# A change to a kernel

A Trainium2 kernel in raw Bass. Each change is traced through the code before it is run; then its result is given, and at the end why.

## The inputs

From the reference program:

~~~python
kernel_name = 'mk_flamingo_gated_d1_seqx_r4_f5d297'
~~~

The reference program's inputs, by name, type and shape:

~~~text
x: float32 [4, 512, 512]
ctx_512: float32 [4, 512, 128]
g_xattn: float32 [1]
g_ffn: float32 [1]
L0_xattn_W: float32 [1, 256]
L0_xattn_b: float32 [1]
L0_ffn_w1: float32 [1408, 512]
L0_ffn_w2: float32 [1408, 512]
L0_ffn_w3: float32 [512, 1408]
~~~

## The kernel

This version passes the check below. Parts that the changes do not touch are left out, as marked.

~~~python
import math
from contextlib import ExitStack
import concourse.bass as bass
from concourse import mybir
ALU = mybir.AluOpType
ACT = mybir.ActivationFunctionType
F32 = mybir.dt.float32
F16 = mybir.dt.float16
AX_X = mybir.AxisListType.X
P = 128
BANK = 512
LN_EPS = 1e-5
# ... lines 13 to 17 left out
def flamingo_gated_ffn(nc, x, ctx_in, g_xattn, g_ffn, W, b, w1, w2, w3, out):
    B, N, D = x.shape
# ... lines 20 to 24 left out
    KH = H // P
# ... lines 26 to 33 left out
    w_t = [w1.rearrange("(t p) d -> p t d", p=P), w2.rearrange("(t p) d -> p t d", p=P),
           w3.rearrange("(t p) h -> p t h", p=P)]
    UNITS = [(0, 1), (1, 2), (2, 4), (4, 6), (6, 8), (8, 10), (10, 12), (12, 14), (14, 16)]
    UNIT = [u for u, (lo, hi) in enumerate(UNITS) for _ in range(lo, hi)]
# ... lines 38 to 48 left out
    SGROUP = [n for n, (lo, hi) in enumerate(SGROUPS) for _ in range(lo, hi)]
    MGROUPS = [(0, 4), (4, 8), (8, 12), (12, 16)]
    MGROUP = [n for n, (lo, hi) in enumerate(MGROUPS) for _ in range(lo, hi)]
    HGROUP = [n for n, (lo, hi) in enumerate(HGROUPS) for _ in range(lo, hi)]
# ... lines 53 to 55 left out
    PIECES = [[(0, 3), (3, 6), (6, 9), (9, 11)], [(0, 3), (3, 6), (6, 9), (9, 11)],
# ... lines 57 to 81 left out
    with es:
# ... lines 83 to 87 left out
        ident32 = sb("ident32", [P, P])
# ... lines 89 to 111 left out
        raw = [raw_room[:, :].rearrange("p (t d) -> p t d", d=D), raw2[:, 0:KH * D].rearrange("p (t d) -> p t d", d=D),
# ... lines 113 to 162 left out
        ps = es.enter_context(nc.psum_tensor("ps", [P, 8 * BANK], F32))
        ps_gate = ps[:, 0:3 * BANK]
        ps_up = ps[:, 3 * BANK:6 * BANK]
        ps_y = [ps[:, 6 * BANK:7 * BANK], ps[:, 7 * BANK:8 * BANK]]
        ps_w16 = [ps[:, (3 + i) * BANK:(4 + i) * BANK].bitcast(F16) for i in range(3)]
        ps_rows = [ps[:, i * BANK:(i + 1) * BANK] for i in range(6)]
        ps_last = [ps_y[(T - 1) % 2][:, 0:HALF], ps[:, 0:HALF]]
        ps_x16 = ps_y[0].bitcast(F16)[:, BANK:2 * BANK]
# ... lines 171 to 186 left out
        w_in = [[sem(f"w_in{w}_{i}") for i in range(4)] for w in range(3)]
        consts = sem("consts")
        spread_ps = sem("spread_ps")
# ... lines 190 to 266 left out
        def _(sp):
            def load_x(i):
                sp.dma_start(c_all[:, i, 0:D], x_t[i]).then_inc(x_in[i], 16)
            def load_w(w, k):
                lo, hi = PIECES[w][k]
                sp.dma_start(raw[w][:, lo:hi, :], w_t[w][:, lo:hi, :]).then_inc(w_in[w][k], 16)
            def load_ctx(n):
                if n == B - 1:
                    sp.wait_ge(w_q_pool, count(CONV_POOL, 2, 0))
                sp.dma_start(ctx_sb[n], ctx_t[n]).then_inc(ctx_ld[n], 16)
# ... lines 277 to 282 left out
            def turn_w3(r):
                sp.wait_ge(w3_clip, r + 1)
                sp.dma_start_transpose(w3T[:, r, :, :], w3q[:, r, :]).then_inc(w3_in[r], 16)
            def turn_x(i):
                sp.wait_ge(xq_done, i + 1)
                if i >= XT:
                    sp.wait_ge(up_ps, i - XT + 1)
                sp.dma_start_transpose(xqT[:, i % XT, :, :], xq[:, i % XQ, :]).then_inc(xT_in[i % XQ], 16)
            def turn_h(t):
                if t == T - 1:
                    sp.wait_ge(hq_last, 1)
                else:
                    sp.wait_ge(hq_done, t + 1)
                if t == 0:
                    sp.wait_ge(wT_ps, NG)
                if t == 2:
                    sp.wait_ge(s_summed, len(LATE))
                if t >= HT:
                    sp.wait_ge(y_ps, t - HT + 1)
                sp.dma_start_transpose(hqT[:, t % HT, :, :], hq[:, t % HQ, :]).then_inc(hT_in[t % HQ], 16)
            def store(t):
                sp.wait_ge(out_done[t % OUTS], t // OUTS + 1)
                sp.dma_start(out_t[t], out_ring[:, t % OUTS, :]).then_inc(out_st[t % OUTS], 16)
            def store_half(n):
                t = T - 1
                c = slice(n * HALF, (n + 1) * HALF)
                sp.wait_ge(out_done[t % OUTS], t // OUTS + 1 + n)
                sp.dma_start(out_t[t][:, c], out_ring[:, t % OUTS, c]).then_inc(out_st[t % OUTS], 16)
            load_ctx(0)
            load_x(0)
            load_w(0, 0)
            load_w(0, 1)
            load_w(0, 2)
            load_w(0, 3)
            load_x(1)
            load_ctx(1)
            load_w(1, 0)
            load_w(1, 1)
            load_w(1, 2)
            load_w(1, 3)
            load_x(2)
            load_x(3)
            load_w(2, 0)
            load_w(2, 1)
            load_w(2, 2)
            load_w(2, 3)
            load_x(4)
            load_x(5)
            load_w_wide()
            load_ctx(2)
            load_x(6)
            load_x(7)
            load_x(8)
# ... lines 336 to 394 stand in the diff
            store_half(0)
            store_half(1)
            for s in range(OUTS):
                sp.wait_ge(out_st[s], 16 * (len(range(s, T, OUTS)) + ((T - 1) % OUTS == s)))
        @block.gpsimd
        def _(pool):
            g = nc.gpsimd
            chain = [0]
            def link(ins):
                chain[0] += 1
                ins.then_inc(smalls_p, 1)
                pool.wait_ge(smalls_p, chain[0])
            g.memset(ones[:, :], 1.0).then_inc(consts, 1)
            link(g.memset(ident32[:, :], 0.0))
            g.affine_select(out=ident32[:, :], in_=ident32[:, :], compare_op=ALU.not_equal, fill=1.0,
                            base=0, pattern=[[-1, P]], channel_multiplier=1).then_inc(consts, 1)
            link(g.memset(ident16[:, :], 0.0))
            g.affine_select(out=ident16[:, :], in_=ident16[:, :], compare_op=ALU.not_equal, fill=1.0,
                            base=0, pattern=[[-1, P]], channel_multiplier=1).then_inc(consts, 1)
# ... lines 414 to 416 left out
            def hidden_floors():
                pool.wait_ge(wT_ps, NG)
                g.memset(hid[:, :, H:H + 1], H_FLOOR)
                g.memset(hid[:, :, H + 1:H + 2], H_EPS).then_inc(floors, 1)
# ... lines 421 to 430 left out
            def mean_x(n):
                lo, hi = MGROUPS[n]
                c = slice(lo, hi)
                pool.wait_ge(stats1, hi)
                pool.wait_ge(th_negs, n + 1)
                g.tensor_tensor(x1_mean[:, c], ln1[:, c, 0], th_neg[:, c], ALU.subtract).then_inc(x_means, 1)
            def affine_x(i):
                pool.wait_ge(icepts, UNIT[i] + 1)
                g.tensor_scalar(c_all[:, i, 0:D], c_all[:, i, 0:D], slope[:, i:i + 1], icept[:, i:i + 1], ALU.mult,
                                ALU.add).then_inc(affine_pool, 1)
            def step_x(u):
                lo, hi = UNITS[u]
                c = slice(lo, hi)
                pool.wait_ge(x_sq_done, hi)
                pool.wait_ge(x_topped, u + 1)
                link(g.tensor_tensor(rnorm[:, c], x1_sq[:, c], minus_half[:, 0:hi - lo], ALU.pow))
                g.tensor_tensor(x_step[:, 0, c], x_top[:, c], rnorm[:, c], ALU.mult).then_inc(x_stepped, 1)
            def dequant_gate(u):
                lo, hi = UNITS[u]
                pool.wait_ge(w_factored, 1)
                pool.wait_ge(x_stepped, u + 1)
                g.tensor_scalar(deq[:, 0, lo:hi], x_step[:, 0, lo:hi], w_deq[:, 0, :], None, ALU.mult).then_inc(dequants, 1)
            def dequant_up(u):
                lo, hi = UNITS[u]
                pool.wait_ge(w_factored, 2)
                pool.wait_ge(x_stepped, u + 1)
                g.tensor_scalar(deq[:, 1, lo:hi], x_step[:, 0, lo:hi], w_deq[:, 1, :], None,
                                ALU.mult).then_inc(dequant_up_0, 1)
            def dequant_x(u):
                lo, hi = UNITS[u]
                pool.wait_ge(w_factored, 2)
                pool.wait_ge(x_stepped, u + 1)
                g.tensor_tensor(deq[:, :, lo:hi], x_step[:, :, lo:hi].broadcast_to([P, 2, hi - lo]),
                                w_deq[:, :, :].broadcast_to([P, 2, hi - lo]), ALU.mult).then_inc(dequants, 1)
            def quant_x(i):
# ... lines 466 to 472 left out
            def add_mean(i):
                pool.wait_ge(xq_done, i + 1)
                pool.wait_ge(x_sq_done, i + 1)
                pool.wait_ge(x_topped, UNIT[i] + 1)
                pool.wait_ge(x_means, MGROUP[i] + 1)
                g.tensor_scalar(c_all[:, i, 0:D], c_all[:, i, 0:D], x1_mean[:, i:i + 1], 1.0, ALU.add,
                                ALU.mult).then_inc(x1_done, 1)
            def conv_rows(u):
                lo, hi = ROWS[u]
                pool.wait_ge(w_scaled, 1)
                g.tensor_scalar(w1q[:, lo - RAW:hi - RAW, :], raw[0][:, lo:hi, :], w_scale[:, 0:1], 1.0, ALU.mult,
                                ALU.mult).then_inc(w1_q, 1)
            def conv_w(w, n):
                pool.wait_ge(w_scaled, w + 1)
                if w < 2:
                    lo, hi = GROUPS[n]
                    g.tensor_scalar(w2q[:, lo:hi, :], raw[w][:, lo:hi, :], w_scale[:, w:w + 1], 1.0, ALU.mult,
                                    ALU.mult).then_inc(w_q_pool, 1)
                else:
                    g.tensor_scalar(w3q[:, n, :], raw[2][:, n, :], w_scale[:, 2:3], 1.0, ALU.mult,
                                    ALU.mult).then_inc(w_q_pool, 1)
            def ctx_product(n):
# ... lines 495 to 503 left out
            def quant_h(t):
# ... lines 505 to 510 left out
                                ALU.mult).then_inc(hq_done, 1)
            def dequant_h(n):
                lo, hi = HGROUPS[n]
                c = slice(lo, hi)
                pool.wait_ge(h_sq_done, hi)
                pool.wait_ge(h_topped, hi)
                if n == 0:
                    pool.wait_ge(w_factored, 3)
                link(g.tensor_tensor(h_r[:, c], h_sq[:, c], minus_half[:, 0:hi - lo], ALU.pow))
                link(g.tensor_tensor(h_step[:, c], h_top[:, c], h_r[:, c], ALU.mult))
                g.tensor_scalar(h_deq[:, c], h_step[:, c], w3_deq[:, 0:1], None, ALU.mult).then_inc(h_deq_done, 1)
            def add_x(t):
                pool.wait_ge(y_out, t + 1)
                o = out_ring[:, t % OUTS, :]
                g.tensor_tensor(o, o, c_all[:, t, 0:D], ALU.add).then_inc(out_done[t % OUTS], 1)
            slopes_x(0)
            affine_x(0)
            slopes_x(1)
            quant_x(0)
# ... lines 530 to 535 stand in the diff
            conv_w(1, 3)
            conv_w(1, 4)
# ... lines 538 to 628 stand in the diff
            def sum_w(w, k):
                piece, lo, hi = ABS_ACT[w][k]
                n = sum(len(a) for a in ABS_ACT[:w]) + k
                if n >= 2:
                    act.wait_ge(w_abs_act, n - 1)
                act.wait_ge(w_in[w][piece], 16)
                v = raw[w][:, lo:hi, :]
                j = junk[:, n % 2, 0:(hi - lo) * v.shape[2]].rearrange("p (t d) -> p t d", t=hi - lo)
                s.activation(j, v, ACT.Abs, accum_out=w_abs[:, w, k:k + 1]).then_inc(w_abs_act, 1)
            def evac_w(w, n):
                act.wait_ge(wT_ps, n + 1)
                dst, src = transposed_w(w, n)
                s.activation(dst, src, ACT.Sign).then_inc(wT_act, 1)
            def evac_rows(t):
                act.wait_ge(w_scaled, 1)
                act.wait_ge(rows_ps, t + 1)
                s.activation(w1T[:, :, t * P:(t + 1) * P], ps_rows[t % 6].rearrange("p (k c) -> p k c", k=KD), ACT.Copy,
                             scale=w_scale[:, 0:1]).then_inc(rows_act, 1)
            def conv_w(w, n):
                act.wait_ge(w_scaled, w + 1)
                lo, hi = GROUPS[n]
                s.activation(w2q[:, lo:hi, :], raw[w][:, lo:hi, :], ACT.Copy, scale=w_scale[:, w:w + 1]).then_inc(w_q_act, 1)
            def store_sj(n):
                act.wait_ge(scores_sb, n + 1)
                act.dma_start(sj_rows[n].rearrange("(p t) -> p t", p=P),
                              s_half[:, n, 1, :]).then_inc(sj_stored[n - PRODUCTS], 16)
            def ctx_out(n):
                act.wait_ge(ct_ps, n + 1)
                s.activation(ctxT[:, n % OUTS, :], ps_y[1], ACT.Copy).then_inc(ct_sb[n], 1)
            def th_neg_x(n):
                lo, hi = MGROUPS[n]
                if n == 0:
                    act.wait_ge(t_ready, 1)
                act.wait_ge(tanh_done, hi)
                s.activation(th_neg[:, lo:hi], th_sum[:, lo:hi], ACT.Identity, bias=t03_all[:, 0:1],
                             scale=t03_neg[:, 0:1]).then_inc(th_negs, 1)
            def affine_x(i):
                act.wait_ge(slopes, SGROUP[i] + 1)
                act.wait_ge(icepts, UNIT[i] + 1)
                s.activation(c_all[:, i, 0:D], c_all[:, i, 0:D], ACT.Identity, bias=icept[:, i:i + 1],
                             scale=slope[:, i:i + 1]).then_inc(affine_act, 1)
            def scores_out(n):
                act.wait_ge(sj_ps, n + 1)
                s.activation(sj_wide[:, n - len(DIRECT), :].rearrange("p (c k) -> p c k", k=TB),
                             ps_y[1].rearrange("p (k c) -> p c k", k=TB), ACT.Copy).then_inc(sj_sb, 1)
            def score(i):
# ... lines 675 to 678 left out
                if n in DIRECT:
                    act.wait_ge(sj_ps, n + 1)
                    s.activation(th_ring[:, i % 4, :].rearrange("p (c k) -> p c k", k=TB),
                                 ps_y[1].rearrange("p (k c) -> p c k", k=TB), ACT.Tanh, bias=s_half[:, n, 0, i % TB:i % TB + 1],
# ... lines 683 to 690 left out
            def square_x(i):
# ... lines 692 to 698 left out
            def evac_x(i):
                act.wait_ge(xT_ps, i + 1)
                s.activation(xqT[:, i % XT, :, :], ps_x16[:, 0:D].rearrange("p (k c) -> p k c", k=KD),
                             ACT.Copy).then_inc(xT_sb, 1)
            def silu(t):
                act.wait_ge(dequants, UNIT[t] + 1)
                if t >= GATES:
                    act.wait_ge(h_done, t - GATES + 1)
                act.wait_ge(gate_ps, t + 1)
                s.activation(gate[:, t % GATES, :], ps_gate[:, 0:H], ACT.Silu,
                             scale=deq[:, 0, t:t + 1]).then_inc(silu_done, 1)
            def square_h(t):
                act.wait_ge(h_done, t + 1)
                if t >= 2:
                    act.wait_ge(h_sq_done, t - 1)
                else:
                    act.wait_ge(w_abs_act, sum(len(a) for a in ABS_ACT))
                if t == 0:
                    act.wait_ge(floors, 1)
                s.activation(junk[:, t % 2, 0:H + 2], hid[:, t % HS, 0:H + 2], ACT.Square, scale=H_SQUARE,
                             accum_out=h_sq[:, t:t + 1]).then_inc(h_sq_done, 1)
            def finish(t):
                act.wait_ge(h_deq_done, HGROUP[t] + 1)
                act.wait_ge(x_means, MGROUP[t] + 1)
                if t >= OUTS:
                    act.wait_ge(out_st[t % OUTS], 16 * (t // OUTS))
                elif t == 2:
                    act.wait_ge(s_summed, 1)
                act.wait_ge(y_ps, t + 1)
                s.activation(out_ring[:, t % OUTS, :], ps_y[t % 2], ACT.Identity, bias=x1_mean[:, t:t + 1],
                             scale=h_deq[:, t:t + 1]).then_inc(y_out, 1)
            for lo, src in [(0, W), (2 * DC, g_xattn.rearrange("(o a) -> o a", o=1)),
                            (2 * DC + 1, g_ffn.rearrange("(o a) -> o a", o=1)),
                            (2 * DC + 2, b.rearrange("(o a) -> o a", o=1))]:
                act.dma_start(row[0:1, lo:lo + src.shape[1]], src).then_inc(row_in, 16)
            act.wait_ge(consts, 1)
            s.activation(junk_x[:, 1, 0:1], ones[:, 0:1], ACT.Silu).then_inc(gates_th, 1)
            def gates():
                act.wait_ge(spread_sb, 1)
                act.wait_ge(gates_th, 1)
                s.activation(t_cols[:, :], g_cols, ACT.Tanh).then_inc(gates_th, 1)
            ctx_out(0)
# ... lines 741 to 856 stand in the diff
            chain = [0]
            def link(ins):
                chain[0] += 1
                ins.then_inc(smalls_v, 1)
                dve.wait_ge(smalls_v, chain[0])
            def spread_out():
                dve.wait_ge(spread_ps, 1)
                v.tensor_scalar(b_quarter[:, :], ps_y[0][:, 2:3], 0.25, None, ALU.mult)
                v.tensor_copy(spread[:, :], ps_y[0][:, 0:5]).then_inc(spread_sb, 1)
            def gate_factors():
                dve.wait_ge(gates_th, 2)
                v.tensor_scalar(t03[:, :], t_cols[:, 0:1], 0.3, None, ALU.mult)
                v.tensor_scalar(t03_neg[:, :], t_cols[:, 0:1], -0.3 / N, None, ALU.mult)
                v.tensor_scalar(t03_all[:, :], t_cols[:, 0:1], -0.3, None, ALU.mult)
                v.tensor_scalar(t04[:, :], t_cols[:, 0:1], 0.4, None, ALU.mult).then_inc(t_ready, 1)
            def ctx_out(n):
                dve.wait_ge(ct_ps, n + 1)
                v.tensor_copy(ctxT[:, n % OUTS, :], ps_y[1]).then_inc(ct_sb[n], 1)
            def half_scores(n):
# ... lines 876 to 878 left out
                v.tensor_scalar(s_half[:, n, :, :],
                                ps_y[0][:, at:at + 2 * TB].rearrange("p (t u) -> p u t", u=2), 0.5, b_quarter[:, 0:1],
                                ALU.mult, ALU.add).then_inc(scores_sb, 1)
            def sum_scores(n):
                dve.wait_ge(ctx_times_w, n - PRODUCTS + 1)
                v.tensor_reduce(out=s_sums[:, n, :, :], in_=ctx_w[:, :, :, :], axis=AX_X, op=ALU.add).then_inc(s_summed, 1)
                dve.wait_ge(s_summed, n - PRODUCTS + 1)
                v.tensor_scalar(s_half[:, n, :, :], s_sums[:, n, :, :], 0.5, b_quarter[:, 0:1], ALU.mult, ALU.add).then_inc(scores_sb, 1)
            def stats_x(u):
# ... lines 888 to 894 left out
            def intercept(u):
# ... lines 896 to 904 left out
            def affine_x(i):
                dve.wait_ge(slopes, SGROUP[i] + 1)
                dve.wait_ge(icepts, UNIT[i] + 1)
                v.tensor_scalar(c_all[:, i, 0:D], c_all[:, i, 0:D], slope[:, i:i + 1], icept[:, i:i + 1], ALU.mult,
                                ALU.add).then_inc(affine_dve, 1)
            def make_x(u):
# ... lines 911 to 920 left out
            def max_x(u):
# ... lines 922 to 929 left out
            def sum_w(w, k):
                piece, lo, hi = ABS_DVE[w][k]
                dve.wait_ge(w_in[w][piece], 16)
                rows = raw[w][:, lo:hi, :].rearrange("p t d -> p (t d)")
                at = len(ABS_ACT[w]) + k
                v.tensor_reduce(out=w_abs[:, w, at:at + 1], in_=rows, axis=AX_X, op=ALU.add,
                                apply_absolute_value=True).then_inc(w_abs_dve, 1)
            def scale_w(w):
# ... lines 938 to 940 left out
                v.reduce_sum(w_tot[:, c], ps_y[0][:, SUMS + w * NABS:SUMS + w * NABS + n], AX_X).then_inc(w_summed, 1)
# ... lines 942 to 944 left out
            def weight_factor(w):
                dve.wait_ge(w_scaled, w + 1)
                if w == 2:
                    v.tensor_scalar(w3_deq[:, 0:1], w_step[:, 2:3], t_cols[:, 1:2], W3_FACTOR, ALU.mult,
                                    ALU.mult).then_inc(w_factored, 1)
                else:
                    v.tensor_scalar(w_deq[:, w, :], w_step[:, w:w + 1], (HUGE if w == 0 else 1.0) / QMAX, None, ALU.mult).then_inc(w_factored, 1)
            def conv_w(w, n):
                dve.wait_ge(w_scaled, w + 1)
                if w < 2:
                    lo, hi = GROUPS[n]
                    dst, src = w2q[:, lo:hi, :], raw[w][:, lo:hi, :]
                else:
                    dst, src = w3q[:, n, :], raw[2][:, n, :]
                v.tensor_scalar(dst, src, w_scale[:, w:w + 1], TINY, ALU.mult, ALU.min).then_inc(w_q_dve, 1)
            def evac_w(w, n):
                dve.wait_ge(wT_ps, n + 1)
                dst, src = transposed_w(w, n)
                v.tensor_scalar(dst, src, -TINY, HUGE, ALU.max, ALU.mult).then_inc(wT_dve, 1)
            def evac_rows(u):
# ... lines 965 to 973 left out
            def clip_w1(c):
# ... lines 975 to 981 left out
            def clip_w3(r):
                if r in CONV_DVE[2]:
                    dve.wait_ge(w_q_dve, count(CONV_DVE, 2, r))
                else:
                    dve.wait_ge(w_q_pool, count(CONV_POOL, 2, r))
                v.tensor_scalar(w3q[:, r, :], w3q[:, r, :], TINY, -TINY, ALU.min, ALU.max).then_inc(w3_clip, 1)
            def hidden(t):
# ... lines 989 to 999 left out
            def max_h(t):
# ... lines 1001 to 1007 left out
            def add_x(t):
                dve.wait_ge(y_out, t + 1)
                o = out_ring[:, t % OUTS, :]
                v.tensor_tensor(o, o, c_all[:, t, 0:D], ALU.add).then_inc(out_done[t % OUTS], 1)
            def quant_last():
                t = T - 1
                dve.wait_ge(h_scaled, t + 1)
                dve.wait_ge(hT_in[t % HQ], 16 * (t // HQ))
                v.tensor_scalar(hq[:, t % HQ, :], hid[:, t % HS, 0:H], h_scale[:, t:t + 1], QMAX * TINY, ALU.mult,
                                ALU.mult).then_inc(hq_last, 1)
            def finish(t):
                dve.wait_ge(out_st[t % OUTS], 16 * (t // OUTS))
                dve.wait_ge(h_deq_done, HGROUP[t] + 1)
                dve.wait_ge(x1_done, t - BY_DVE + 1)
                dve.wait_ge(y_ps, t + 1)
                v.scalar_tensor_tensor(out=out_ring[:, t % OUTS, :], in0=ps_y[t % 2], scalar=h_deq[:, t:t + 1],
                                       in1=c_all[:, t, 0:D], op0=ALU.mult, op1=ALU.add).then_inc(out_done[t % OUTS], 1)
            def finish_half(n):
                t = T - 1
                c = slice(n * HALF, (n + 1) * HALF)
                dve.wait_ge(out_st[t % OUTS], 16 * (t // OUTS))
                dve.wait_ge(h_deq_done, HGROUP[t] + 1)
                dve.wait_ge(x1_done, t - BY_DVE + 1)
# ... lines 1031 to 1138 stand in the diff
            add_x(11)
            quant_last()
            add_x(12)
            add_x(13)
            finish(14)
            finish_half(0)
            finish_half(1)
        @block.tensor
        def _(pe):
            m = nc.tensor
            def spread_row():
                pe.wait_ge(row_in, 64)
                m.matmul(ps_y[0][:, 0:3], ones[0:1, :], row[0:1, 2 * DC:2 * DC + 3], start=True, stop=True)
                m.matmul(ps_y[0][:, 3:4], row[0:1, 0:DC], ones[0:1, 0:1], start=True, stop=True)
                m.matmul(ps_y[0][:, 4:5], row[0:1, DC:2 * DC], ones[0:1, 0:1], start=True, stop=True).then_inc(spread_ps, 1)
            def spare_left(by, n):
                pe.wait_ge({"spread": spread_sb, "scores": scores_sb, "sums": w_summed, "x": xT_sb}[by], n)
            def turn_ctx(n):
                pe.wait_ge(ctx_ld[n], 16)
                if n == 1:
                    pe.wait_ge(tanh_done, TB)
                for k in range(TB):
                    last = m.transpose(ps_y[1][:, k * P:(k + 1) * P], ctx_sb[n][:, k, :], ident32[:, :])
                last.then_inc(ct_ps, 1)
            def scores(n, by, last_n):
                pe.wait_ge(spread_sb, 1)
                spare_left(by, last_n)
                pe.wait_ge(ct_sb[n], 1)
                for k in range(TB):
                    at = SCORES + 2 * (n * TB + k)
                    last = m.matmul(ps_y[0][:, at:at + 2], ctxT[:, n % OUTS, k * P:(k + 1) * P], w_cols, start=True, stop=True)
                last.then_inc(scores_ps, 1)
            def spread_scores(n):
                pe.wait_ge(scores_sb, n + 1)
                for k in range(TB):
                    last = m.transpose(ps_y[1][:, k * P:(k + 1) * P], s_half[:, n, 1, k:k + 1].broadcast_to([P, P]),
                                       ident32[:, :])
                last.then_inc(sj_ps, 1)
            def turn_x(i, by, last_n):
                pe.wait_ge(xq_done, i + 1)
                spare_left(by, last_n)
# ... lines 1180 to 1185 stand in the diff
                pe.wait_ge(w_abs_dve, sum(len(a) for a in ABS_DVE[:w + 1]))
                n = len(ABS_ACT[w]) + len(ABS_DVE[w])
                m.matmul(ps_y[0][:, SUMS + w * NABS:SUMS + w * NABS + n], ones[:, :], w_abs[:, w, 0:n], start=True,
                         stop=True).then_inc(w_sum_ps, 1)
            def w_left(w, n):
                if count(OUT_ACT, w, n):
                    pe.wait_ge(wT_act, count(OUT_ACT, w, n))
                if count(OUT_DVE, w, n):
                    pe.wait_ge(wT_dve, count(OUT_DVE, w, n))
            def rows_left(t):
                if rows_by(ROWS_ACT, t + 1):
                    pe.wait_ge(rows_act, rows_by(ROWS_ACT, t + 1))
                if rows_by(ROWS_DVE, t + 1):
                    pe.wait_ge(rows_dve, rows_by(ROWS_DVE, t + 1))
            def turn_rows(u):
                lo, hi = ROWS[u]
                if u < RAW:
                    for piece, (first, end) in enumerate(PIECES[0]):
                        if first <= u < end:
                            pe.wait_ge(w_in[0][piece], 16)
# ... lines 1206 to 1209 left out
                for k in range(KD):
                    for t in range(lo, hi):
                        if u < RAW:
                            last = m.transpose(ps_rows[u % 6][:, k * P:(k + 1) * P], raw[0][:, t, k * P:(k + 1) * P],
                                               ident32[:, :])
# ... lines 1215 to 1219 left out
            def turn_w(w, n):
# ... lines 1221 to 1254 left out
            def gate_product(t):
                if t >= 1:
                    pe.wait_ge(silu_done, t)
                product(t, 0, ps_gate, gate_ps)
# ... lines 1259 to 1264 left out
            def last_product(t):
# ... lines 1266 to 1268 left out
                        pe.wait_ge(w3_in[r], 16)
                    pe.wait_ge(scores_sb, PRODUCTS)
                    pe.wait_ge(xT_sb, BY_PE)
                elif t == 1:
                    pe.wait_ge(sj_sb, PRODUCTS - len(DIRECT))
                else:
                    pe.wait_ge(y_out, t - 1)
                pe.wait_ge(hT_in[t % HQ], 16 * (t // HQ + 1))
                if t == T - 1:
                    pe.wait_ge(silu_done, T)
                    for n in range(2):
                        for k in range(KH):
                            last = m.matmul(ps_last[n], hqT[:, t % HT, k, :],
                                            w3T[:, n * KD // 2:(n + 1) * KD // 2, k, :], start=(k == 0), stop=(k == KH - 1))
                        last.then_inc(y_ps, 1)
                    return
                for k in range(KH):
                    last = m.matmul(ps_y[t % 2], hqT[:, t % HT, k, :], w3T[:, :, k, :], start=(k == 0), stop=(k == KH - 1))
                last.then_inc(y_ps, 1)
# ... lines 1288 to 1316 stand in the diff
            gate_product(1)
            sum_w(2, "x", 2)
            up_product(1)
            gate_product(2)
            up_product(2)
            gate_product(3)
            up_product(3)
            gate_product(4)
            up_product(4)
            gate_product(5)
            up_product(5)
            gate_product(6)
            up_product(6)
            last_product(0)
# ... lines 1331 to 1360 stand in the diff
            last_product(13)
            last_product(14)
            last_product(15)
_INS = ['x', 'ctx_512', 'g_xattn', 'g_ffn', 'L0_xattn_W', 'L0_xattn_b', 'L0_ffn_w1', 'L0_ffn_w2', 'L0_ffn_w3']
_OUTS = [((4, 512, 512), 'float32')]
def kernel(**inputs):
    import numpy as _np
    import concourse.bacc as _bacc
    from concourse import mybir as _mybir
    from concourse.bass_utils import run_bass_kernel_spmd as _run
    nc = _bacc.Bacc("TRN2", target_bir_lowering=False, num_devices=1)
    arrays, args = {}, []
    for name in _INS:
        a = _np.ascontiguousarray(inputs[name])
        arrays[f"in_{name}_dram"] = a
        args.append(nc.dram_tensor(f"in_{name}_dram", a.shape, _mybir.dt.from_np(a.dtype), kind="ExternalInput").ap())
    for i, (shape, dtype) in enumerate(_OUTS):
        dt = _mybir.dt.from_np(_np.dtype(dtype))
# ... lines 1379 to 1382 left out
~~~

## The check

Each version is built for the chip and then run in the instruction-level simulator with its race detector on. The run must end, and the outputs must be finite and agree with the reference within bounds. A version can fail by a data race, a semaphore race, a deadlock, NaN or inf, wrong values, a read of memory that it has not written, or a refusal by the build. The simulator fills memory that was never written with NaN and refuses most reads of bytes that still belong to an earlier tile.

## Change 1, to the kernel above

~~~diff
--- before.py
+++ after.py
@@ -336,59 +336,59 @@
             load_x(9)
             load_x(10)
             load_x(11)
+            load_x(12)
             turn_x(2)
             turn_x(3)
+            load_x(13)
+            load_x(14)
+            turn_w3(0)
             turn_x(4)
-            turn_w3(0)
-            load_x(12)
-            load_x(13)
             turn_x(5)
-            load_x(14)
+            turn_w3(1)
             load_x(15)
+            load_ctx(3)
+            turn_h(0)
             spread_sj(2)
-            turn_h(0)
             turn_x(6)
-            turn_w3(1)
-            load_ctx(3)
+            turn_h(1)
             turn_w3(2)
             turn_w3(3)
-            turn_h(1)
             turn_x(7)
             turn_h(2)
+            turn_h(3)
+            turn_x(8)
             spread_sj(3)
-            turn_x(8)
-            turn_h(3)
+            store(0)
             turn_h(4)
+            turn_x(9)
             turn_h(5)
-            turn_x(9)
-            store(0)
             turn_x(10)
+            store(1)
+            turn_h(6)
             turn_x(11)
-            turn_h(6)
-            store(1)
             store(2)
-            turn_x(12)
             turn_h(7)
             store(3)
+            turn_x(12)
             turn_h(8)
+            turn_x(13)
+            store(4)
+            turn_x(14)
+            store(5)
             turn_h(9)
-            store(4)
-            store(5)
-            turn_x(13)
-            turn_x(14)
+            turn_h(10)
+            turn_h(11)
             turn_x(15)
+            turn_h(12)
             store(6)
-            turn_h(10)
             store(7)
-            turn_h(11)
-            turn_h(12)
-            turn_h(13)
             store(8)
             store(9)
+            turn_h(13)
+            store(10)
             turn_h(14)
-            store(10)
+            store(11)
             turn_h(15)
-            store(11)
             store(12)
             store(13)
             store(14)
@@ -530,6 +530,7 @@
             affine_x(1)
             conv_rows(7)
             step_x(0)
+            dequant_gate(0)
             conv_rows(8)
             slopes_x(2)
             conv_w(1, 2)
@@ -538,91 +539,90 @@
             affine_x(2)
             affine_x(3)
             quant_x(1)
-            dequant_gate(0)
+            hidden_floors()
+            dequant_up(0)
             step_x(1)
-            dequant_up(0)
+            ctx_product(2)
             dequant_x(1)
-            ctx_product(2)
-            hidden_floors()
             quant_x(2)
             slopes_x(3)
+            quant_x(3)
             step_x(2)
-            quant_x(3)
             conv_w(2, 0)
+            dequant_x(2)
             conv_w(2, 1)
-            dequant_x(2)
             quant_x(4)
+            conv_w(2, 2)
+            mean_x(0)
             quant_x(5)
             step_x(3)
+            dequant_x(3)
             quant_h(0)
-            dequant_x(3)
-            conv_w(2, 2)
             quant_h(1)
             quant_x(6)
-            quant_x(7)
             conv_w(2, 3)
             dequant_h(0)
+            quant_x(7)
             step_x(4)
+            dequant_x(4)
+            quant_h(2)
+            ctx_product(3)
             slopes_x(4)
-            ctx_product(3)
-            mean_x(0)
             affine_x(8)
-            dequant_x(4)
-            mean_x(1)
-            quant_h(2)
             affine_x(9)
-            dequant_h(1)
-            quant_x(8)
             quant_h(3)
             add_x(0)
+            quant_x(8)
             quant_h(4)
-            quant_h(5)
+            dequant_h(1)
             quant_x(9)
+            mean_x(1)
             step_x(5)
             dequant_x(5)
+            quant_h(5)
             dequant_h(2)
             add_x(1)
             slopes_x(5)
             quant_x(10)
+            quant_h(6)
+            step_x(6)
+            dequant_x(6)
             add_x(2)
             quant_x(11)
-            step_x(6)
-            dequant_x(6)
-            quant_h(6)
+            affine_x(14)
+            quant_h(7)
+            mean_x(2)
+            add_x(4)
+            quant_x(12)
             dequant_h(3)
-            add_x(4)
-            quant_h(7)
-            quant_x(12)
+            quant_h(8)
+            affine_x(15)
+            quant_x(13)
+            dequant_h(4)
+            step_x(7)
             add_x(5)
-            affine_x(14)
-            quant_h(8)
+            dequant_x(7)
+            quant_x(14)
+            step_x(8)
             quant_h(9)
-            dequant_h(4)
-            affine_x(15)
+            quant_x(15)
+            quant_h(10)
+            quant_h(11)
+            dequant_x(8)
             add_x(6)
-            step_x(7)
-            quant_x(13)
-            quant_x(14)
-            mean_x(2)
-            quant_x(15)
+            quant_h(12)
+            dequant_h(5)
+            dequant_h(6)
+            mean_x(3)
+            quant_h(13)
             add_x(8)
-            dequant_x(7)
-            quant_h(10)
-            mean_x(3)
             add_x(9)
-            step_x(8)
-            dequant_h(5)
-            dequant_x(8)
-            quant_h(11)
-            dequant_h(6)
-            quant_h(12)
+            add_x(10)
+            quant_h(14)
+            dequant_h(7)
             add_mean(14)
-            quant_h(13)
-            dequant_h(7)
-            quant_h(14)
-            add_x(10)
+            add_mean(15)
             dequant_h(8)
-            add_mean(15)
         @block.scalar
         def _(act):
             s = nc.scalar
@@ -741,116 +741,116 @@
             gates()
             sum_w(0, 0)
             score(0)
+            score(1)
+            score(2)
             sum_w(0, 1)
-            score(1)
             sum_w(0, 2)
+            score(3)
             sum_w(0, 3)
-            score(2)
-            square_x(0)
-            score(3)
+            ctx_out(1)
             evac_rows(0)
             evac_rows(4)
-            ctx_out(1)
+            square_x(0)
+            sum_w(1, 0)
+            sum_w(1, 1)
+            evac_x(0)
+            sum_w(1, 2)
+            square_x(1)
+            scores_out(1)
+            sum_w(2, 0)
+            th_neg_x(0)
+            conv_w(1, 1)
             evac_rows(5)
-            sum_w(1, 0)
-            evac_x(0)
-            sum_w(1, 1)
-            sum_w(1, 2)
-            scores_out(1)
-            conv_w(1, 1)
-            sum_w(2, 0)
-            sum_w(2, 1)
+            score(4)
             evac_w(1, 1)
             evac_w(1, 2)
             evac_w(1, 3)
             evac_w(1, 4)
-            square_x(1)
-            score(4)
+            sum_w(2, 1)
             silu(0)
             evac_x(1)
+            square_x(2)
             sum_w(2, 2)
-            square_x(2)
             square_x(3)
             score(5)
             silu(1)
             score(6)
+            score(7)
             affine_x(4)
-            score(7)
             affine_x(5)
-            store_sj(2)
             silu(2)
             affine_x(6)
-            th_neg_x(0)
+            square_h(0)
+            affine_x(7)
+            silu(3)
+            store_sj(2)
             square_x(4)
             square_x(5)
-            affine_x(7)
-            silu(3)
-            square_h(0)
+            square_x(6)
             silu(4)
-            square_x(6)
             square_h(1)
+            square_h(2)
+            silu(5)
+            square_x(7)
+            square_h(3)
+            square_h(4)
+            silu(6)
             score(8)
-            square_x(7)
-            silu(5)
-            square_h(2)
-            th_neg_x(1)
             score(9)
-            square_h(3)
-            silu(6)
-            finish(0)
-            store_sj(3)
-            square_x(8)
-            square_h(4)
             score(10)
             score(11)
+            finish(0)
+            square_h(5)
+            square_x(8)
+            finish(1)
+            store_sj(3)
+            affine_x(10)
+            th_neg_x(1)
+            affine_x(11)
+            square_x(9)
+            square_h(6)
+            th_neg_x(2)
             silu(7)
-            affine_x(10)
-            affine_x(11)
-            square_h(5)
-            square_x(9)
-            square_x(10)
-            finish(1)
-            th_neg_x(2)
-            square_x(11)
             score(12)
             score(13)
-            square_h(6)
-            finish(2)
             silu(8)
             score(14)
             square_h(7)
+            finish(2)
+            finish(3)
+            square_x(10)
             silu(9)
+            square_x(11)
+            score(15)
+            finish(4)
+            silu(10)
             square_h(8)
-            finish(3)
-            silu(10)
-            finish(4)
-            square_x(12)
-            score(15)
-            square_x(13)
             finish(5)
+            finish(6)
             square_h(9)
             silu(11)
-            square_h(10)
-            finish(6)
-            finish(7)
-            finish(8)
+            square_x(12)
+            square_x(13)
+            th_neg_x(3)
             silu(12)
             square_x(14)
+            square_h(10)
             square_x(15)
             square_h(11)
+            finish(7)
             silu(13)
-            finish(9)
-            th_neg_x(3)
+            silu(14)
+            finish(8)
             square_h(12)
             square_h(13)
-            silu(14)
+            square_h(14)
+            finish(9)
             finish(10)
             silu(15)
-            square_h(14)
-            square_h(15)
             finish(11)
             finish(12)
             finish(13)
+            square_h(15)
         @block.vector
         def _(dve):
             v = nc.vector
@@ -1031,108 +1031,108 @@
                 dve.wait_ge(y_ps, t + 1 + n)
                 v.scalar_tensor_tensor(out=out_ring[:, t % OUTS, c], in0=ps_last[n], scalar=h_deq[:, t:t + 1],
                                        in1=c_all[:, t, c], op0=ALU.mult, op1=ALU.add).then_inc(out_done[t % OUTS], 1)
+            stats_x(0)
             spread_out()
             gate_factors()
-            stats_x(0)
             half_scores(0)
             sum_w(0, 0)
             intercept(0)
+            make_x(0)
             sum_w(0, 1)
-            make_x(0)
             sum_w(0, 2)
+            max_x(0)
             stats_x(1)
             scale_w(0)
             evac_rows(1)
-            max_x(0)
+            evac_rows(2)
             intercept(1)
-            evac_rows(2)
             sum_w(1, 0)
+            evac_rows(3)
+            weight_factor(0)
             half_scores(1)
-            evac_rows(3)
-            evac_rows(6)
+            make_x(1)
             clip_w1(0)
-            clip_w1(1)
-            make_x(1)
+            max_x(1)
             stats_x(2)
             scale_w(1)
-            weight_factor(0)
+            conv_w(1, 0)
+            weight_factor(1)
+            conv_w(1, 5)
+            evac_rows(6)
+            evac_w(1, 0)
+            intercept(2)
             evac_rows(7)
-            conv_w(1, 0)
-            intercept(2)
+            sum_w(2, 0)
+            clip_w1(1)
+            stats_x(3)
             evac_rows(8)
-            conv_w(1, 5)
-            evac_w(1, 0)
-            max_x(1)
-            weight_factor(1)
-            sum_w(2, 0)
-            stats_x(3)
             evac_w(1, 5)
             make_x(2)
             stats_x(4)
             max_x(2)
             hidden(0)
-            sum_scores(2)
+            max_h(0)
             intercept(3)
             scale_w(2)
-            max_h(0)
             hidden(1)
+            intercept(4)
+            clip_w3(0)
             make_x(3)
-            intercept(4)
             max_x(3)
             hidden(2)
-            clip_w3(0)
+            sum_scores(2)
+            clip_w3(1)
             make_x(4)
+            hidden(3)
             max_h(1)
-            hidden(3)
             max_x(4)
-            clip_w3(1)
-            stats_x(5)
+            weight_factor(2)
             hidden(4)
             clip_w3(2)
+            clip_w3(3)
+            max_h(2)
+            hidden(5)
+            stats_x(5)
             stats_x(6)
-            weight_factor(2)
-            clip_w3(3)
-            hidden(5)
+            hidden(6)
+            sum_scores(3)
             intercept(5)
-            max_h(2)
-            sum_scores(3)
             max_h(3)
             make_x(5)
+            intercept(6)
             max_x(5)
-            stats_x(7)
-            hidden(6)
-            intercept(6)
             max_h(4)
             make_x(6)
             max_h(5)
+            hidden(7)
+            stats_x(7)
             max_x(6)
-            hidden(7)
-            max_h(6)
             stats_x(8)
             hidden(8)
+            max_h(6)
             intercept(7)
             affine_x(12)
+            intercept(8)
+            affine_x(13)
+            hidden(9)
+            make_x(7)
+            add_x(3)
             max_h(7)
+            max_x(7)
             max_h(8)
-            hidden(9)
-            affine_x(13)
-            make_x(7)
+            max_h(9)
             hidden(10)
-            max_x(7)
-            max_h(9)
-            intercept(8)
+            make_x(8)
+            hidden(11)
+            max_x(8)
             max_h(10)
-            add_x(3)
-            make_x(8)
-            max_x(8)
-            hidden(11)
+            max_h(11)
             hidden(12)
-            max_h(11)
+            hidden(13)
             add_x(7)
-            hidden(13)
             max_h(12)
+            hidden(14)
             max_h(13)
-            hidden(14)
             max_h(14)
             hidden(15)
             max_h(15)
@@ -1180,6 +1180,9 @@
                 for k in range(KD):
                     last = m.transpose(ps_x16[:, k * P:(k + 1) * P], xq[:, i % XQ, k * P:(k + 1) * P], ident16[:, :])
                 last.then_inc(xT_ps, 1)
+            def spare(n):
+                for _ in range(n):
+                    m.transpose(ps_y[0][:, P:2 * P], ident32[:, :], ident32[:, :])
             def sum_w(w, by, last_n):
                 spare_left(by, last_n)
                 pe.wait_ge(w_abs_act, sum(len(a) for a in ABS_ACT[:w + 1]))
@@ -1288,29 +1291,37 @@
             pe.wait_ge(consts, 3)
             turn_ctx(0)
             spread_row()
+            spare(4)
             scores(0, "spread", 1)
             spread_scores(0)
             turn_rows(0)
             turn_rows(1)
             turn_rows(2)
+            turn_rows(3)
+            spare(4)
             sum_w(0, "scores", 1)
-            turn_rows(3)
+            turn_ctx(1)
             turn_rows(4)
+            spare(4)
+            scores(1, "sums", 1)
+            spare(4)
+            turn_x(0, "scores", 2)
             turn_rows(5)
-            turn_ctx(1)
-            scores(1, "sums", 1)
+            spread_scores(1)
+            spare(4)
+            sum_w(1, "x", 1)
             turn_rows(6)
-            turn_x(0, "scores", 2)
             turn_rows(7)
+            spare(4)
+            turn_w(1, 0)
             turn_rows(8)
-            spread_scores(1)
-            sum_w(1, "x", 1)
-            turn_w(1, 0)
+            spare(4)
             turn_w(1, 1)
             turn_w(1, 2)
             turn_w(1, 3)
             turn_w(1, 4)
             turn_w(1, 5)
+            spare(4)
             gate_product(0)
             turn_x(1, "sums", 2)
             up_product(0)
@@ -1331,30 +1342,30 @@
             gate_product(7)
             last_product(1)
             last_product(2)
-            gate_product(8)
             up_product(7)
             last_product(3)
+            gate_product(8)
             up_product(8)
-            last_product(4)
             gate_product(9)
             up_product(9)
+            last_product(4)
+            last_product(5)
             gate_product(10)
+            last_product(6)
+            gate_product(11)
             up_product(10)
-            last_product(5)
-            gate_product(11)
-            last_product(6)
+            last_product(7)
             up_product(11)
             gate_product(12)
-            last_product(7)
             last_product(8)
             up_product(12)
-            last_product(9)
             gate_product(13)
             up_product(13)
-            last_product(10)
             gate_product(14)
             up_product(14)
+            last_product(9)
             gate_product(15)
+            last_product(10)
             up_product(15)
             last_product(11)
             last_product(12)
~~~

### Trace

1. Hunks in diff order.
   - SP: reorders `load_x`, `turn_x`, `turn_w3`, `load_ctx(3)`, `turn_h`, `store`.
   - Pool: moves `dequant_gate(0)`, `hidden_floors`, `mean_x`, `affine_x(14/15)`, `quant_*`, `dequant_*`, `add_*`.
   - ACT: reorders `score`, `ctx_out(1)`, `square_x`, `evac_rows(5)`, `th_neg_x`, `silu`, `finish`.
   - DVE: `stats_x(0)` goes before `spread_out`; `max_x(0)`, `evac_rows`, `clip_w1(1)`, `sum_scores` and others move.
   - PE: new `spare(n)`, n fp32 transposes of `ident32` into `ps_y[0][:, P:2 * P]` (bank 6, columns 128..255), with no wait and no increment.
   - PE: eight `spare(4)` calls; `turn_ctx(1)`, `scores(1)`, `turn_x(0)`, `turn_w(1, 0)` and the late products move.

2. Does the new ACT place of `ctx_out(1)` lock up? It waits `ct_ps` 2 from PE `turn_ctx(1)`, which follows `sum_w(0, "scores", 1)`. That matmul needs ACT `sum_w(0, 0..3)`, all issued before `ctx_out(1)`, DVE `sum_w(0, 0..2)`, and `scores_sb` 1 from `half_scores(0)`. `turn_ctx(1)` also needs `tanh_done` 4 (TB tiles), from `score(0..3)`, which also come first. The printed waits allow progress.

3. Does `max_x(0)` ahead of `scale_w(0)` close a cycle? ACT `square_x(0)` now sits behind `evac_rows(0)`, which needs `w_scaled` 1. A cycle needs `max_x` to wait for the square. The body of `max_x` is left out; `step_x` and `add_mean` wait `x_sq_done` and `x_topped` separately, so no printed line makes one follow the other. Unsettled, not counted.

4. PE then runs `scores(1, "sums", 1)`, `turn_x(0, "scores", 2)` and `sum_w(1, "x", 1)`. `half_scores(1)` follows `scale_w(0)` on DVE. `evac_x(0)` on ACT gives `xT_sb` 1 and comes before `sum_w(1, 2)`, which waits only for loads and an earlier abs. `turn_w(1, 0)` before `turn_rows(8)` matches DVE, where `evac_w(1, 0)` precedes `clip_w1(1)` and `evac_rows(8)`. The hidden bodies decide the rest.

5. The gates: `th_neg_x(0..3)` need `tanh_done` 4, 8, 12, 16; the last `score` before each is 3 (4 tiles done), 7, 11, 15. `hidden_floors` waits for `wT_ps` NG; Pool's `conv_w(1, 2..4)` precede it, and ACT's `evac_w(1, 1..4)` need nothing from later Pool work in the printed lines. `turn_h(2)` needs `s_summed` 2: `sum_scores(3)` follows `hidden(6)`, whose `up_product(6)` precedes `last_product(0)`. No cycle is seen there.

6. Is `spare` itself legal? `ident32` is [128, 128] fp32 and PE has passed `pe.wait_ge(consts, 3)`. The output is 128 fp32 columns in one bank. The x16 view is fp16 512..1023, so fp32 columns 256..511: no overlap with 128..255. SCORES and SUMS constants are left out. Operands close.

7. Who else touches bank 6 while `spare` writes? After `spread_row()`, whose last matmul increments `spread_ps` 1, PE issues `spare(4)` at once. DVE, on `dve.wait_ge(spread_ps, 1)`, reads `ps_y[0][:, 2:3]` and `ps_y[0][:, 0:5]`. These are bank 6, the same partitions and all four quadrants. The first line that orders PE after this read is `pe.wait_ge(spread_sb, 1)` in `scores(0)`, after the spare. Nothing orders the four transposes against the reads.

8. Do disjoint columns save it? The Trainium skill's PSUM page says two engines on one bank and quadrant at once collide even at disjoint columns, and that the guard must be by bank. The code guarded so: `turn_x(1, "sums", 2)` waits for the sums to leave the bank though it writes columns 256 and up. `spare` calls no `spare_left`.

9. Other trips: `sum_w(0)` increments `w_sum_ps`, then `turn_ctx(1)`, `turn_rows(4)`, `spare(4)` run with `w_summed` not awaited until `scores(1)`; the `v.reduce_sum` over `ps_y[0]` may overlap. After `turn_x(0)`, the spare behind `spread_scores(1)` has no wait on `xT_sb`, and `evac_x(0)` reads bank 6 on ACT. Several sites repeat the fault.

10. Weighing: the printed reorderings show no cycle. The unordered PE write against the DVE read of bank 6 at the first `spare(4)` comes earliest and exists on every schedule as a missing order; whether accesses overlap in time depends on `stats_x(0)`. The forecast is a PSUM bank conflict.

Verdict before the run: it fails with a data race (chance of passing: 30 in 100).

### Result

The version failed with a data race.

~~~text
PsumBankConflict: PSUM bank conflict (core 0): DVE READ(ps) and the earlier PE WRITE(ps) both use PSUM bank 6, partitions 0-31, and nothing orders them: the earlier instruction is PE instruction #11 and engine DVE is only synchronized with PE instructions through #7.
Prior Instruction I-1430 :  PE Matmult out=[dt.float32@ps_set+3200:[[4096, 128], [1, 128]]] in=[dt.float32@ident32_set:[[128, 128], [1, 128]], dt.float32@ident32_set:[[128, 128], [1, 128]]] start_tensor_calc=True stop_tensor_calc=True is_transpose=True tile_size=(128, 128) tile_position=(0, 0) 
Current Instruction I-983 : DVE TensorScalarPtr wait:S[spread_ps]>=1 out=[dt.float32@b_quarter_set:[[1, 128], [1, 1]]] in=[dt.float32@ps_set+3074:[[4096, 128], [1, 1]], 0.25] op0=AluOpType.mult reverse0=False op1=AluOpType.bypass reverse1=False apply_transpose=False is_tensor_scalar_addr=False is_scalar_tensor_tensor=False is_tensor_tensor_scan=False negate_second_output=False 
~~~

## Trying a fix

Step 7, with step 9, found this: I-1430 is a `spare(4)` write to bank 6 and I-983 the `b_quarter` read. Five spares need their bank's last reader awaited: `spread` 1, `sums` 1, `scores` 2, `x` 1, `sums` 2. The other three already follow such a wait.

~~~diff
--- before.py
+++ after.py
@@ -1292,4 +1292,5 @@
             turn_ctx(0)
             spread_row()
+            spare_left("spread", 1)
             spare(4)
             scores(0, "spread", 1)
@@ -1303,14 +1304,18 @@
             turn_ctx(1)
             turn_rows(4)
+            spare_left("sums", 1)
             spare(4)
             scores(1, "sums", 1)
+            spare_left("scores", 2)
             spare(4)
             turn_x(0, "scores", 2)
             turn_rows(5)
             spread_scores(1)
+            spare_left("x", 1)
             spare(4)
             sum_w(1, "x", 1)
             turn_rows(6)
             turn_rows(7)
+            spare_left("sums", 2)
             spare(4)
             turn_w(1, 0)
~~~

Each added wait follows the increment of the last DVE or ACT read of bank 6, so every spare is ordered. Four of the waits recur in the next PE block. The wait for `sums` 2 is likely implied by `turn_w(1, 0)`, since `conv_w(1, 0)` follows `scale_w(1)` on DVE. A cycle or race in the moved calls, whose bodies are partly left out, remains the main risk. Chance of passing: 82 in 100.

The patched version passed the check.

The run passed, so the missing order at the first spare is gone and the moved calls showed no cycle; the patched version was not run on a chip. The patch cures the fault: each of the five spares now waits for the last DVE or ACT reader of bank 6. It gives up the overlap of those transposes with the reads. No run tested the later four waits alone, and the remark on `turn_w(1, 0)` guessed at a left-out body. The word "already" in the fix holds by the printed lines only for the spare before `sum_w(0, "scores", 1)`, which follows the wait in `spread_scores(0)`; the last two spares follow the added wait for `sums` 2.

## Why change 1 failed

The deciding rule, from the message and the Trainium skill's PSUM page, is that two engines must be kept apart per bank and quadrant. Before the change, the next PE write to bank 6 after `spread_row()` was in `scores(0, "spread", 1)`, behind its wait for `spread_sb`.

On a chip the page describes a hardware error and wrong reads when the accesses overlap; nothing in the failing version prevents overlap, though it depends on timing (not run).

The trace in hindsight. Steps 7 and 8 decided it: the missing order and the bank rule. Step 8 puts the guard more strictly than the page, which asks for it by bank and quadrant and calls by bank the simple version; here the write and the read share all four quadrants, so the finding stands.

Step 5 is false in one number: the last `score` before `th_neg_x(1)` is 11, not 7. More tiles are done there than its wait needs, so the step's finding stands. Step 10's finding stands too.

Steps 3 and 4 rested on left-out bodies such as `max_x`; the patched version keeps those reorderings, which settles for the simulator that they do not deadlock. The further spare sites in step 9 are faults of the same kind by the printed lines, though the message names only the first pair. Step 9 leaves out two more, the spares after `scores(1, "sums", 1)` and after `turn_rows(7)`. The patched version guards all of these.

To carry over. When filler matmuls or transposes are added on PE, check that they are ordered against every other engine's accesses to the same PSUM bank and quadrant, even at unused columns.
